# A change to a kernel

A Trainium2 kernel in raw Bass. Each change is traced through the code before it is run; then its result is given, and at the end why.

## The inputs

The reference program's inputs, by name, type and shape:

~~~text
L0_attn_x: float32 [8, 1024, 256]
L0_attn_Wq: float32 [256, 256]
L0_attn_bq: float32 [256]
L0_attn_Wk: float32 [256, 256]
L0_attn_bk: float32 [256]
L0_attn_Wv: float32 [256, 256]
L0_attn_bv: float32 [256]
L0_attn_Wo: float32 [256, 256]
L0_attn_bo: float32 [256]
L0_attn_g1: float32 [256]
L0_attn_b1: float32 [256]
L0_attn_W1: float32 [256, 1024]
L0_attn_c1: float32 [1024]
L0_attn_W2: float32 [1024, 256]
L0_attn_c2: float32 [256]
L0_attn_g2: float32 [256]
L0_attn_b2: float32 [256]
L0_ffn_gate_w: float32 [8, 256]
L0_ffn_expert_w: float32 [8, 256, 256]
~~~

## The kernel

This version passes the check below. Parts that the changes do not touch are left out, as marked.

~~~python
from contextlib import ExitStack
import concourse.bass as bass
from concourse import mybir
from concourse.alu_op_type import AluOpType as ALU
ACT = mybir.ActivationFunctionType
F32 = mybir.dt.float32
F16 = mybir.dt.float16
BF16 = mybir.dt.bfloat16
AX = mybir.AxisListType
P = 128
W = 64
HD = 16
WS = 16.0
# ... lines 14 to 21 stand in the diff
    def __init__(self, sem, per, credit=0):
        self.sem, self.per, self.credit = sem, per, credit
    def at(self, b, k):
        return b * self.per + (k + self.credit)
def build(nc, x, Wq, bq_c, Wk, bk_c, Wv, bv, Wo, bo, g1_c, b1, W1, c1_c, W2, c2, g2, b2, gateT, expT, b1_c, g1_row, out):
    NB, S, D = x.shape
    F = W1.shape[1]
    E = gateT.shape[1]
    H = D // HD
    T = S // P
    DC = D // P
    FC = F // P
    HALF = S // 2
    TH = T // 2
    G = H // 4
    STEPS = G * T
# ... lines 38 to 44 stand in the diff
    QW = 4 * W
    KW = 3 * HD
    NT = T + E - 1
    RUN = 3
    EXP_SCALE = HD ** -0.5 / (WS * WS)
    VW = 32
    x_v = x.rearrange("b (t p) d -> b p t d", p=P)
    out_v = out.rearrange("b (t p) d -> b p t d", p=P)
    res_dram = nc.dram_tensor("res_dram", (NB, P, T, D), F32, kind="Internal").ap()
    pair_dram = nc.dram_tensor("pair_dram", (2, 2, 4, 2, 3, HD, S), F16, kind="Internal").ap()
# ... lines 55 to 62 stand in the diff
    def tiles_at(t):
        return range(max(0, 2 * t - (2 * T - NT)), 2 * t + 2 - (2 * T - NT))
    with ExitStack() as ctx:
        def sb(name, shape, dt):
            return ctx.enter_context(nc.sbuf_tensor(name, shape, dt))
        def count(name, per, credit=0):
            return Count(ctx.enter_context(nc.semaphore(name)), per, credit)
# ... lines 70 to 72 left out
        ones16 = sb("ones16", [P, P], F16)
        wqk_h, wqk_l = sb("wqk_h", [P, DC, 2 * D], F16), sb("wqk_l", [P, DC, 2 * D], F16)
        wvg_h, wvg_l = sb("wvg_h", [P, DC, D + E], F16), sb("wvg_l", [P, DC, D + E], F16)
# ... lines 76 to 82 left out
        bc = sb("bc", [P, 6, D], F32)
        iota8 = sb("iota8", [P, E], F32)
        before = sb("before", [P, P], F16)
# ... lines 86 to 88 left out
        neghalf = sb("neghalf", [P, T], F32)
# ... lines 90 to 93 left out
        tr_h, tr_l = sb("tr_h", [P, DC, S], F16), sb("tr_l", [P, DC, S], F16)
# ... lines 95 to 99 left out
        v_a = sb("v_a", [P, T, H, VW], F32)
# ... lines 101 to 103 left out
        sc = sb("sc", [P, T, E], F32)
# ... lines 105 to 107 left out
        oh16 = sb("oh16", [P, T + 1, E], F16)
# ... lines 109 to 115 left out
        st = sb("st", [P, 3, T, 6], F32)
        mv = sb("mv", [P, 3, T, 2], F32)
        ve = sb("ve", [P, 3, T], F32)
        rs = sb("rs", [P, 3, T], F32)
        nm = sb("nm", [P, 2, T], F32)
# ... lines 121 to 129 left out
        xs_h, xs_l = (pool2[:, (T + 2 + i) * D:(T + 3 + i) * D].bitcast(F16).rearrange("p (s c q) -> p s c q", s=2, c=DC) for i in range(2))
        xs = xn[:, 0:2 * RUN, :]
        ys = xn[:, 2 * RUN:T, :]
        attn = g32[:, 0, :].rearrange("p (s d) -> p s d", s=2)
# ... lines 134 to 140 stand in the diff
        prep = count("prep", 0)
        pprep = count("pprep", 0)
        prep_mm = count("prep_mm", 0)
# ... lines 144 to 148 left out
        v_ps, v_ev = count("v_ps", T), count("v_ev", 2 * T)
        onehot = count("onehot", 6)
        kept = count("kept", 1)
        rank_ps, route = count("rank_ps", 1), count("route", 12)
# ... lines 153 to 158 left out
        res_p = count("res_p", 3 * T)
        xs_fill = count("xs_fill", 0)
        stack = [count(f"stack{i}", 16 * 4) for i in range(2)]
# ... lines 162 to 174 stand in the diff
        f_ps, bn2, ag2, ve2, rs2, f1 = (count(n, T) for n in ("f_ps", "bn2", "ag2", "ve2", "rs2", "f1"))
        r2 = count("r2", T, credit=1)
        f2 = count("f2", T, credit=TH + 1)
        passed = ctx.enter_context(nc.semaphore("passed"))
# ... lines 179 to 188 left out
        def _(sp):
# ... lines 190 to 250 left out
            def sorted_tiles(b, x_next=True):
                load_sorted(b, 0)
                load_sorted(b, 1)
                for i in range(NT):
                    if i % RUN == RUN - 1 and i // RUN + 2 < NT // RUN:
# ... lines 256 to 264 stand in the diff
            def load_res(b):
                sp.wait_ge(res_st.sem, res_st.at(b, 16))
                sp.sem_inc(passed, 1)
                sp.wait_ge(out_st.sem, out_st.at(b, 0))
                sp.dma_start(res_r[:, :, :], res_dram[b]).then_inc(res_in.sem, 16)
            def max_rows_out(b, g):
                sp.wait_ge(mT_ev.sem, mT_ev.at(b, g + 1))
                sp.dma_start(max_dram[g].rearrange("h (t c) -> (h t) c", t=T), mT[:, g, :]).then_inc(mx_st.sem, 16)
            def max_rows_in(b, g):
                sp.wait_ge(mx_st.sem, mx_st.at(b, 16 * (g + 1)))
# ... lines 275 to 281 stand in the diff
            def store_out(b):
                sp.wait_ge(f2.sem, f2.at(b, T))
# ... lines 284 to 317 left out
        def _(pool):
# ... lines 319 to 324 left out
            def rstd(b, i, veps, rsd, t=None):
                if t is None:
                    pool.wait_ge(veps.sem, veps.at(b, 1))
                    nc.gpsimd.tensor_tensor(rs[:, i, :], ve[:, i, :], neghalf[:, :], ALU.pow).then_inc(rsd.sem, 1)
                else:
# ... lines 330 to 335 stand in the diff
                                         base=0, pattern=[[-1, P]], channel_multiplier=1))
            rstd(0, 0, ve0, rs0)
            step(nc.gpsimd.iota(iota8[:, :], pattern=[[1, E]], base=-E, channel_multiplier=0, allow_small_or_imprecise_dtypes=True))
# ... lines 339 to 431 left out
            def add_fetched(b):
                pool.wait_ge(res_in.sem, res_in.at(b, 16))
                pool.sem_inc(passed, 1)
                pool.wait_ge(y_in.sem, y_in.at(b, 16 * T))
                for t in range(T):
                    nc.gpsimd.tensor_tensor(res_r[:, t, :], res_r[:, t, :], x_sb[:, t, :], ALU.add).then_inc(res_y.sem, 1)
            def turn(b, last):
                if not last:
                    rstd(b + 1, 0, ve0, rs0)
                for k in range(STEPS):
                    band(b, k)
# ... lines 443 to 449 stand in the diff
                if not last:
# ... lines 451 to 466 left out
        def _(dve):
# ... lines 468 to 531 left out
            def xn_low(b, u):
                hf, c = divmod(u, DC)
                dve.wait_ge(xT_h.sem, xT_h.at(b, u + 1))
                s = slice(hf * HALF, hf * HALF + HALF)
                nc.vector.tensor_tensor(tr_l[:, c, s], MB[u % 2][:, :], tr_h[:, c, s], ALU.subtract).then_inc(xT_l.sem, 1)
            def n1_low(b, u):
                hf, c = divmod(u, DC)
                dve.wait_ge(nT_h.sem, nT_h.at(b, u + 1))
                s = slice(hf * HALF, hf * HALF + HALF)
                nc.vector.tensor_tensor(tr_l[:, c, s], MB[u % 2][:, :], tr_h[:, c, s], ALU.subtract).then_inc(nT_l.sem, 1)
            def qk_low(b, u):
                o, hf = u % 4 // 2 * 2 + u // 4, u % 2
                dve.wait_ge(qk_hi.sem, qk_hi.at(b, u + 1))
# ... lines 545 to 563 stand in the diff
                dve.wait_ge(onehot.sem, onehot.at(b, 1))
                nc.vector.tensor_tensor(oh[:, :, :], sc[:, :, :], mx8[:, 0, :].unsqueeze(2).broadcast_to([P, T, E]),
                                        ALU.is_ge).then_inc(onehot.sem, 1)
                dve.wait_ge(onehot.sem, onehot.at(b, 2))
                iota_b = iota8[:, :].unsqueeze(1).broadcast_to([P, T, E])
                nc.vector.tensor_tensor(oh2[:, 0:T, :], oh[:, :, :], iota_b, ALU.mult).then_inc(onehot.sem, 1)
                dve.wait_ge(onehot.sem, onehot.at(b, 3))
                nc.vector.tensor_reduce(mx8[:, 1, :], oh2[:, 0:T, :], AX.X, ALU.min).then_inc(onehot.sem, 1)
                dve.wait_ge(onehot.sem, onehot.at(b, 4))
                nc.vector.tensor_tensor(oh[:, :, :], iota_b, mx8[:, 1, :].unsqueeze(2).broadcast_to([P, T, E]),
# ... lines 574 to 580 stand in the diff
                                             full[:, :].unsqueeze(1).broadcast_to([P, E, E]), ALU.is_gt).then_inc(route.sem, 1)
                dve.wait_ge(route.sem, route.at(b, 1))
                nc.vector.tensor_reduce(tiles[:, 0, :], cnt, AX.X, ALU.add).then_inc(route.sem, 1)
                dve.wait_ge(route.sem, route.at(b, 2))
                nc.vector.tensor_tensor(cnt, tiles[:, 0:1, :].broadcast_to([P, E, E]), upto[:, :, :], ALU.mult).then_inc(route.sem, 1)
                dve.wait_ge(route.sem, route.at(b, 3))
                nc.vector.tensor_reduce(tiles[:, 1, :], cnt, AX.X, ALU.add).then_inc(route.sem, 1)
                dve.wait_ge(route.sem, route.at(b, 4))
                nc.vector.tensor_tensor(tiles[:, 2, :], tiles[:, 1, :], tiles[:, 0, :], ALU.subtract).then_inc(route.sem, 1)
            def routing_positions(b):
                dve.wait_ge(route.sem, route.at(b, 5))
                nc.vector.scalar_tensor_tensor(out=oh2[:, 0:T, :], in0=tiles[:, 2:3, :].broadcast_to([P, T, E]), scalar=float(P),
                                                    in1=ranked[:, 0:T, :], op0=ALU.mult, op1=ALU.add).then_inc(route.sem, 1)
                dve.wait_ge(route.sem, route.at(b, 6))
                nc.vector.tensor_tensor(oh2[:, 0:T, :], oh2[:, 0:T, :], oh[:, :, :], ALU.mult).then_inc(route.sem, 1)
                dve.wait_ge(route.sem, route.at(b, 7))
                nc.vector.tensor_reduce(posf[:, :], oh2[:, 0:T, :], AX.X, ALU.add).then_inc(route.sem, 1)
                dve.wait_ge(route.sem, route.at(b, 8))
                nc.vector.tensor_copy(pos[:, :], posf[:, :]).then_inc(route.sem, 1)
# ... lines 600 to 612 left out
            def maxima(b, j):
                g, t = divmod(j, T)
                for n, par in enumerate((1, 0)):
                    dve.wait_ge(S_ps.sem, S_ps.at(b, 2 * j + n + 1))
                    dve.sem_inc(passed, 1)
                    nc.vector.tensor_reduce(m_sb[:, 4 * g + par:4 * g + 4:2, t],
                                            SB[par][:, 0:2 * WIN].rearrange("p (h c) -> p h c", h=2), AX.X, ALU.max).then_inc(mx.sem, 1)
            def max_cols(b, g):
                dve.wait_ge(mT_ps.sem, mT_ps.at(b, g + 1))
                nc.vector.tensor_scalar(mT[:, g, :], XB[g][0:4 * T, 0:P], -1.0 / KONE, None,
                                        ALU.mult).then_inc(mT_ev.sem, 1)
# ... lines 624 to 627 left out
            def normalize(b, t):
                dve.wait_ge(t1_ps.sem, t1_ps.at(b, t + 1))
                o = MB[t % 2][:, :].rearrange("p (h w) -> p h w", h=H)
                nc.vector.reciprocal(rec[:, t, :], o[:, :, HD]).then_inc(rc.sem, 1)
# ... lines 632 to 634 left out
                nc.vector.tensor_tensor(attn[:, t % 2, :].rearrange("p (h d) -> p h d", h=H), o[:, :, 0:HD],
                                        rec[:, t, :].unsqueeze(2).broadcast_to([P, H, HD]), ALU.mult).then_inc(att.sem, 1)
            def b_sum(b, t):
                dve.wait_ge(wo_ps.sem, wo_ps.at(b, t + 1))
# ... lines 639 to 662 stand in the diff
                                               op0=ALU.mult, op1=ALU.add).then_inc(r2.sem, 1)
# ... lines 664 to 666 left out
                dve.sem_inc(passed, 1)
                nc.vector.bn_aggr(mv[:, 2, t, :], st[:, 2, t, :]).then_inc(ag2.sem, 1)
                dve.wait_ge(ag2.sem, ag2.at(b, t + 1))
                nc.vector.tensor_scalar(ve[:, 2, t:t + 1], mv[:, 2, t, 1:2], EPS, None, ALU.add).then_inc(ve2.sem, 1)
            def f_out(b, t):
                nc.vector.scalar_tensor_tensor(out=n1[:, t, :], in0=n1[:, t, :], scalar=mv[:, 2, t, 0:1],
                                               in1=bc[:, 2, :], op0=ALU.subtract, op1=ALU.mult).then_inc(f1.sem, 1)
                dve.wait_ge(f1.sem, f1.at(b, t + 1))
                dve.sem_inc(passed, 1)
                dve.wait_ge(rs2.sem, rs2.at(b, t + 1))
                nc.vector.scalar_tensor_tensor(out=res_r[:, t, :], in0=n1[:, t, :], scalar=rs[:, 2, t:t + 1],
                                               in1=res_r[:, t, :], op0=ALU.mult, op1=ALU.add).then_inc(f2.sem, 1)
            def gelu_low(b, u):
                hf, c = divmod(u, FC)
# ... lines 681 to 700 stand in the diff
                dve.sem_inc(passed, 1)
                for t in range(T):
                    for i in tiles_at(t):
                        if not last:
# ... lines 705 to 712 stand in the diff
                        for i in range(2 * (t - TH), 2 * (t - TH) + 2):
# ... lines 714 to 716 left out
                if b < NB - 2:
# ... lines 718 to 725 stand in the diff
                        band(b, k)
                    if XN_AT <= k < XN_AT + TH and not last:
# ... lines 728 to 731 left out
                    if not last:
# ... lines 733 to 743 stand in the diff
            assert done == N_PREP_Z
# ... lines 745 to 751 left out
                xn_low(0, u)
# ... lines 753 to 759 stand in the diff
            routing_positions(0)
# ... lines 761 to 766 left out
            for j in range(LEAD - T):
                maxima(0, j)
# ... lines 769 to 776 stand in the diff
            c1_stage(1)
            assert done == N_PREP, done
# ... lines 779 to 783 left out
        def _(act):
# ... lines 785 to 793 left out
            def weights_b():
# ... lines 795 to 797 left out
                high(w2_h[:, :, :], SW2)
# ... lines 799 to 812 stand in the diff
                nc.scalar.activation(qk_h[:, o, hf * HALF:hf * HALF + HALF], QB[u % 2][:, :], ACT.Identity,
                                     bias=bqk[:, o:o + 1]).then_inc(qk_hi.sem, 1)
            def xs_high(b, i):
                act.wait_ge(xs_ps.sem, xs_ps.at(b, i + 1))
                nc.scalar.activation(xs_h[:, i % 2, :, :], TB[i % 2][:, 0:D].rearrange("p (c q) -> p c q", c=DC),
                                     ACT.Copy).then_inc(xs_hi.sem, 1)
# ... lines 819 to 837 left out
            def gelu_high(b, u):
                hf, c = divmod(u, FC)
# ... lines 840 to 845 left out
            def turn(b, last):
# ... lines 847 to 860 left out
                for t in range(T):
                    act.wait_ge(t2_ps.sem, t2_ps.at(b, t + 1))
                    if t >= 2:
# ... lines 864 to 876 stand in the diff
                    act.wait_ge(u_ps.sem, u_ps.at(b, u + 1))
                    if u >= 2:
                        act.wait_ge(g_lo.sem, g_lo.at(b, u - 1))
                    nc.scalar.activation(g32[:, u % 2, :], TB[u % 2][:, :], ACT.Gelu_apprx_tanh, bias=c1c[:, c:c + 1],
                                         scale=1.0 / WS).then_inc(gel.sem, 1)
                gelu_high(b, 2 * FC - 1)
                if not last:
                    act.wait_ge(g_lo.sem, g_lo.at(b, 2 * FC))
# ... lines 885 to 907 left out
        def _(pe):
            pe.sem_inc(f2.sem, f2.credit)
            pe.sem_inc(r2.sem, r2.credit)
            def b1_w1():
                pe.wait_ge(wb_in.sem, 16 * N_WB)
                for f in range(FC):
                    for c in range(DC):
                        mm = nc.tensor.matmul(MB[0][:, f:f + 1], SW1[:, c, f * P:f * P + P], cols[:, 1, c:c + 1],
                                              start=(c == 0), stop=(c == DC - 1))
                mm.then_inc(prep_mm.sem, 1)
            def triple(dst, lh, ll, rh, rl, start, stop):
                n = len(lh)
                for c in range(n):
                    nc.tensor.matmul(dst, lh[c], rh[c], start=start and c == 0, stop=False)
                    nc.tensor.matmul(dst, lh[c], rl[c], start=False, stop=False)
                for c in range(n):
                    mm = nc.tensor.matmul(dst, ll[c], rh[c], start=False, stop=stop and c == n - 1)
                return mm
            def transposes(src, u, ps):
                hf, c = divmod(u, DC)
                for tt in range(TH):
                    mm = nc.tensor.transpose(MB[u % 2][:, tt * P:tt * P + P], src[:, hf * TH + tt, c * P:c * P + P], ident[:, :])
# ... lines 930 to 937 left out
            def qk_third(b, u, part):
                o, hf = u % 4 // 2 * 2 + u // 4, u % 2
# ... lines 940 to 942 left out
                if part == 0:
# ... lines 944 to 947 left out
                    if u == 0 and b:
                        pe.wait_ge(mT_ev.sem, mT_ev.at(b - 1, 3))
                if part < 2:
                    nc.tensor.matmul(dst, wqk_h[:, part, f], tr_h[:, part, s], start=part == 0, stop=False)
                    nc.tensor.matmul(dst, wqk_h[:, part, f], tr_l[:, part, s], start=False, stop=False)
# ... lines 953 to 979 stand in the diff
            def sorted_transposes(b, i):
# ... lines 981 to 985 left out
                for c in range(DC):
                    mm = nc.tensor.transpose(TB[i % 2][:, c * P:c * P + P], xs[:, i % (2 * RUN), c * P:c * P + P], ident[:, :])
                mm.then_inc(xs_ps.sem, 1)
            def sorted_expert(b, i):
# ... lines 990 to 996 left out
                mm = triple(TB[i % 2][:, 0:D], [xs_h[:, i % 2, c, :] for c in range(DC)], [xs_l[:, i % 2, c, :] for c in range(DC)],
# ... lines 998 to 1016 left out
                return nc.tensor.matmul(dst, ident16[r, :], band, start=False, stop=True, skip_group_check=True)
# ... lines 1018 to 1024 stand in the diff
                if j == 2 * T and par == 1:
                    pe.wait_ge(stack[1].sem, stack[1].at(b, 64))
                    pe.sem_inc(passed, 1)
                if not first or u >= 2:
                    pe.wait_ge(mx.sem, mx.at(b, u - 1))
                    pe.sem_inc(passed, 1)
            def scores(b, j, first=False):
                for par in (1, 0):
                    scores_wait(b, j, par, first)
                t = j % T
                for i in range(2):
                    for n in range(2):
                        for par in (1, 0):
                            score_mm(SB[par], n, j, par, i)
                for n in range(2):
                    for par in (1, 0):
                        mm = mask_mm(SB[par], n, t, par)
                        if n == 1:
                            mm.then_inc(S_ps.sem, 1)
            def scores_half(b, j, par):
# ... lines 1045 to 1048 left out
                for n in range(2):
                    mm = mask_mm(SB[par], n, j % T, par)
                mm.then_inc(S_ps.sem, 1)
            def max_cols(b, g):
                pe.wait_ge(mx.sem, mx.at(b, 2 * T * (g + 1)))
                if g == 2 and b < NB - 1:
                    pe.wait_ge(xT_l.sem, xT_l.at(b + 1, 3))
                nc.tensor.transpose(XB[g][0:4 * T, 0:P], m_sb[:, 4 * g:4 * g + 4, :].rearrange("p h t -> p (h t)"),
                                    ident[:, :]).then_inc(mT_ps.sem, 1)
            def scores_t(b, k, par):
                g, t = divmod(k, T)
                u = 2 * k + par
                if k == 0 and par == 0:
# ... lines 1062 to 1068 stand in the diff
                    pe.sem_inc(passed, 1)
                for i in range(2):
                    mm = score_t_mm(TB[par], k, par, i)
                mm.then_inc(ST_ps.sem, 1)
            def values(b, k):
# ... lines 1074 to 1087 left out
                for hf in range(2):
# ... lines 1089 to 1091 left out
                    first = t == 0 if hf == 0 else t == TH - 1
                    last = t == TH if hf == 0 else t == T - 1
                    for hl in range(4):
                        q0 = a - (t * P - W)
                        mm = nc.tensor.matmul(OB[hf][32 * hl:32 * hl + 32, a - hf * HALF:z - hf * HALF],
                                              v_a[:, t, 4 * g + hl, :], prob[:, (k + 2) % 3, hl, q0:q0 + z - a],
# ... lines 1098 to 1103 stand in the diff
                        if t % TH == 0:
                            pe.wait_ge(oT_ev.sem, oT_ev.at(b, 2 * G - 1 + t // TH))
                        if t == 0:
                            if last:
                                pe.wait_ge(mT_ev.sem, mT_ev.at(b, G))
                            else:
                                pe.wait_ge(qk_lo.sem, qk_lo.at(b + 1, 8))
                        if t >= 2:
                            pe.wait_ge(att.sem, att.at(b, t - 1))
# ... lines 1113 to 1118 stand in the diff
                        if t >= 2:
                            pe.wait_ge(aT_ev.sem, aT_ev.at(b, t - 1))
                        for c in range(DC):
                            mm = nc.tensor.transpose(TB[t % 2][:, c * P:c * P + P], attn[:, t % 2, c * P:c * P + P], ident[:, :])
                        mm.then_inc(t2_ps.sem, 1)
                    if s >= 4:
                        t = s - 4
                        pe.wait_ge(aT_ev.sem, aT_ev.at(b, t + 1))
                        if t >= 2:
                            pe.wait_ge(r1.sem, r1.at(b, t - 1))
                        for c in range(DC):
                            mm = nc.tensor.matmul(OB[t % 2][:, 0:D], aT[:, t % 2, c, :], wo[:, c, :], start=(c == 0), stop=(c == DC - 1))
                        mm.then_inc(wo_ps.sem, 1)
            def n1_transposes(b, u, last=False):
                if u % DC == 0:
                    pe.wait_ge(n1_rdy.sem, n1_rdy.at(b, TH * (u // DC) + TH))
                if u >= 2:
                    pe.wait_ge(nT_l.sem, nT_l.at(b, u - 1))
                transposes(n1, u, nT_ps)
            def w1_unit(b, u, last):
                hf, f = divmod(u, FC)
# ... lines 1140 to 1147 stand in the diff
                            [tr_h[:, c, s] for c in range(DC)], [tr_l[:, c, s] for c in range(DC)], True, True)
                mm.then_inc(u_ps.sem, 1)
            def w2_tile(b, t, last):
                hf = t // TH
# ... lines 1152 to 1173 stand in the diff
                            if i == 0:
                                pe.wait_ge(gel.sem, gel.at(b, 2 * FC))
                            sorted_transposes(b + 1, i)
                    w2_tile(b, t, last)
                    for i in tiles_at(t):
# ... lines 1179 to 1191 stand in the diff
                        if not last:
                            for third in list(thirds_at(k))[par:par + 1]:
                                qk_third(b + 1, *divmod(third, 3))
                        if 1 <= k and k - 1 + LEAD < STEPS:
                            scores_half(b, k - 1 + LEAD, 1 - par)
                    if XT_AT <= k < XT_AT + 4 and not last:
                        xn_transposes(b + 1, k - XT_AT)
# ... lines 1199 to 1206 stand in the diff
                xn_transposes(0, u, first=True)
            pe.wait_ge(prep.sem, N_PREP_A)
# ... lines 1209 to 1215 stand in the diff
            ranks(0, first=True)
            pe.wait_ge(prep.sem, N_PREP_EX)
            for j in range(LEAD - T):
                scores(0, j, first=True)
# ... lines 1220 to 1227 stand in the diff
            pe.wait_ge(prep.sem, N_PREP)
            for b in range(NB - 1):
# ... lines 1230 to 1237 left out
def kernel(**inputs):
# ... lines 1239 to 1244 left out
    def add(name, a):
# ... lines 1246 to 1266 left out
~~~

## The check

Each version is built for the chip and then run in the instruction-level simulator with its race detector on. The run must end, and the outputs must be finite and agree with the reference within bounds. A version can fail by a data race, a semaphore race, a deadlock, NaN or inf, wrong values, a read of memory that it has not written, or a refusal by the build. The simulator fills memory that was never written with NaN and refuses most reads of bytes that still belong to an earlier tile.

## Change 1, to the kernel above

~~~diff
--- before.py
+++ after.py
@@ -14,8 +14,8 @@
 KONE = 256.0
 NEG = -1.0e30
 EPS = 1e-5
-LEAD = 14
-MAX_AT = 4
+LEAD = 18
+MAX_AT = {10: 2, 16: 3}
 ROUTE_POS = 9
 LAG = 2
 class Count:
@@ -38,7 +38,7 @@
     SHARED = range(22, 28)
     XN_AT = 2
     XT_AT = XN_AT + 4
-    QK_AT = T + MAX_AT
+    QK_AT = T + 4
     RES_AT = XN_AT + 4
     assert XT_AT + 4 <= QK_AT
     WIN = 3 * W
@@ -55,8 +55,8 @@
     xs_dram = nc.dram_tensor("xs_dram", (NT * P, D), F32, kind="Internal").ap()
     ys_dram = nc.dram_tensor("ys_dram", (NT * P, D), F32, kind="Internal").ap()
     max_dram = nc.dram_tensor("max_dram", (G, 4, S), F16, kind="Internal").ap()
-    W1_STEPS = range(5, 2 * FC, 2)
-    assert len(W1_STEPS) + T == LEAD
+    W1_STEPS = range(1, 2 * FC, 2)
+    assert 2 + len(W1_STEPS) + T == LEAD
     def thirds_at(k):
         n = STEPS - QK_AT
         return range(max(0, k - QK_AT) * 24 // n, max(0, k + 1 - QK_AT) * 24 // n) if k < STEPS else range(0)
@@ -134,7 +134,7 @@
         aT = g32[:, 1, :].rearrange("p (s c q) -> p s c q", s=2, c=DC)
         bank = [ctx.enter_context(nc.psum_tensor(f"bank{i}", [P, 512], F32)) for i in range(8)]
         SB, TB, OB, MB = bank[0:2], bank[2:4], bank[4:6], bank[6:8]
-        QB, VB = MB, OB + TB
+        QB, VB = MB, SB
         XB = [MB[0], MB[1], MB[0], SB[1]]
         wa_in, wb_in = count("wa_in", 0), count("wb_in", 0)
         prep_hi = count("prep_hi", 0)
@@ -162,13 +162,14 @@
         pair_st = [count(f"pair_st{i}", 16 * 6) for i in range(2)]
         res_st, res_in, out_st = count("res_st", 16), count("res_in", 16), count("out_st", 16, credit=1)
         S_ps, mx = count("S_ps", 2 * STEPS), count("mx", 2 * STEPS)
-        mT_ps, mT_ev, mrow = count("mT_ps", G), count("mT_ev", G), count("mrow", 32 * G)
+        mT_ps, mT_ev = count("mT_ps", G), count("mT_ev", G)
+        mrow = [count(f"mrow{i}", 32 * G // 2) for i in range(2)]
         mx_st = count("mx_st", 16 * G)
         ST_ps, ex_done, masked, pv = (count(n, k) for n, k in (("ST_ps", 2 * STEPS), ("exp_done", 2 * STEPS), ("masked", 2 * STEPS - len(SHARED)), ("pv", STEPS)))
         masked_v = count("masked_v", len(SHARED))
         oT_ev = count("oT_ev", 2 * G)
         t1_ps, rc, att, t2_ps, aT_ev, wo_ps = (count(n, T) for n in ("t1_ps", "rc", "att", "t2_ps", "aT_ev", "wo_ps"))
-        r1, bn1, ag1, ve1, rs1, nm1, n1_rdy = (count(n, k) for n, k in (("r1", T), ("bn1", T), ("ag1", T), ("ve1", 1), ("rs1", 1), ("nm1", 1), ("n1_rdy", T)))
+        r1, bn1, ag1, ve1, rs1, nm1, n1_rdy = (count(n, k) for n, k in (("r1", T), ("bn1", T), ("ag1", T), ("ve1", 2), ("rs1", 2), ("nm1", 2), ("n1_rdy", T)))
         nT_ps, nT_h, nT_l = count("nT_ps", 4), count("nT_h", 4), count("nT_l", 4)
         u_ps, gel, g_hi, g_lo = (count(n, 2 * FC) for n in ("u_ps", "gel", "g_hi", "g_lo"))
         h_rdy = count("h_rdy", 2 * T)
@@ -256,9 +257,9 @@
                         load_sorted(b, i // RUN + 2)
                     sp.wait_ge(y_ev.sem, y_ev.at(b, i + 1))
                     sp.dma_start(ys_dram[i * P:i * P + P, :], ys[:, i % 2, :]).then_inc(y_st[i % 2].sem, 16)
-                    if i == 6:
+                    if i == 3:
                         max_rows_out(b, 0)
-                    if i == 8:
+                    if i == 5:
                         max_rows_in(b, 0)
                     if i == 2 and x_next:
                         load_x(b + 1)
@@ -275,7 +276,7 @@
                 for a in range(2):
                     r = W * a + 3 * HD
                     sp.dma_start(q_s[r:r + 1, 4 * g + a:4 * g + 4:2, W:W + S],
-                                 max_dram[g:g + 1, a::2, :]).then_inc(mrow.sem, 16)
+                                 max_dram[g:g + 1, a::2, :]).then_inc(mrow[g % 2].sem, 16)
             def max_rows(b, g):
                 max_rows_out(b, g)
                 max_rows_in(b, g)
@@ -330,6 +331,10 @@
                     pool.wait_ge(veps.sem, veps.at(b, t + 1))
                     nc.gpsimd.tensor_tensor(rs[:, i, t:t + 1], ve[:, i, t:t + 1], neghalf[:, 0:1],
                                             ALU.pow).then_inc(rsd.sem, 1)
+            def rstd_half(b, hf):
+                s = slice(hf * TH, hf * TH + TH)
+                pool.wait_ge(ve1.sem, ve1.at(b, hf + 1))
+                nc.gpsimd.tensor_tensor(rs[:, 1, s], ve[:, 1, s], neghalf[:, 0:TH], ALU.pow).then_inc(rs1.sem, 1)
             step(nc.gpsimd.memset(ident[:, :], 0.0))
             step(nc.gpsimd.memset(neghalf[:, :], -0.5))
             step(nc.gpsimd.affine_select(out=ident[:, :], in_=ident[:, :], compare_op=ALU.not_equal, fill=1.0,
@@ -443,7 +448,8 @@
                     if RES_AT <= k < RES_AT + 2 * T and not last:
                         residual_tile(b + 1, k - RES_AT)
                 fetch(b, last)
-                rstd(b, 1, ve1, rs1)
+                for hf in range(2):
+                    rstd_half(b, hf)
                 if not last:
                     residual_attn(b + 1)
                 add_fetched(b)
@@ -545,19 +551,13 @@
                 s = slice(hf * HALF, hf * HALF + HALF)
                 nc.vector.scalar_tensor_tensor(out=qk_l[:, o, s], in0=QB[u % 2][:, :], scalar=bqk[:, o:o + 1],
                                                in1=qk_h[:, o, s], op0=ALU.add, op1=ALU.subtract).then_inc(qk_lo.sem, 1)
-            def c2_stage(b, first=False):
-                for t in range(T):
-                    if t == 2 and not first:
-                        nm1_stage(b - 1)
-                    dve.wait_ge(v_ps.sem, v_ps.at(b, t + 1))
-                    nc.vector.scalar_tensor_tensor(
-                        out=v_a[:, t, :, 0:HD], in0=VB[t % 4][:, 0:D].rearrange("p (h d) -> p h d", h=H),
-                        scalar=1.0 / WS, in1=bc[:, 1, :].rearrange("p (h d) -> p h d", h=H),
-                        op0=ALU.mult, op1=ALU.add).then_inc(v_ev.sem, 1)
-                    nc.vector.tensor_copy(sc[:, t, :], VB[t % 4][:, D:D + E]).then_inc(v_ev.sem, 1)
-                    if t == T - 2 and not first:
-                        for u in range(2):
-                            n1_low(b - 1, u)
+            def v_out(b, t):
+                dve.wait_ge(v_ps.sem, v_ps.at(b, t + 1))
+                nc.vector.scalar_tensor_tensor(
+                    out=v_a[:, t, :, 0:HD], in0=VB[t % 2][:, 0:D].rearrange("p (h d) -> p h d", h=H),
+                    scalar=1.0 / WS, in1=bc[:, 1, :].rearrange("p (h d) -> p h d", h=H),
+                    op0=ALU.mult, op1=ALU.add).then_inc(v_ev.sem, 1)
+                nc.vector.tensor_copy(sc[:, t, :], VB[t % 2][:, D:D + E]).then_inc(v_ev.sem, 1)
             def one_hot(b):
                 dve.wait_ge(v_ev.sem, v_ev.at(b, 2 * T))
                 nc.vector.tensor_reduce(mx8[:, 0, :], sc[:, :, :], AX.X, ALU.max).then_inc(onehot.sem, 1)
@@ -574,7 +574,7 @@
                                         ALU.is_equal).then_inc(onehot.sem, 1)
                 dve.wait_ge(onehot.sem, onehot.at(b, 5))
                 nc.vector.tensor_copy(oh16[:, 0:T, :], oh[:, :, :]).then_inc(onehot.sem, 1)
-            ranked = SB[0][:, 0:(T + 1) * E].rearrange("p (t e) -> p t e", e=E)
+            ranked = OB[0][:, 0:(T + 1) * E].rearrange("p (t e) -> p t e", e=E)
             def routing_tiles(b):
                 dve.wait_ge(rank_ps.sem, rank_ps.at(b, 1))
                 nc.vector.tensor_tensor(cnt, ranked[:, T, :].unsqueeze(2).broadcast_to([P, E, E]),
@@ -639,24 +639,36 @@
                 nc.vector.tensor_tensor(n1[:, t, :], OB[t % 2][:, 0:D], xnbo[:, t, :], ALU.add).then_inc(r1.sem, 1)
                 dve.wait_ge(r1.sem, r1.at(b, t + 1))
                 bn(b, 1, t, n1[:, t, :], bn1, t)
-            def b_stage(b):
+            def n1_stats(b, hf):
+                dve.wait_ge(bn1.sem, bn1.at(b, hf * TH + TH))
+                dve.sem_inc(passed, 1)
+                for t in range(hf * TH, hf * TH + TH):
+                    nc.vector.bn_aggr(mv[:, 1, t, :], st[:, 1, t, :]).then_inc(ag1.sem, 1)
+                dve.wait_ge(ag1.sem, ag1.at(b, hf * TH + TH))
+                s = slice(hf * TH, hf * TH + TH)
+                nc.vector.tensor_scalar(ve[:, 1, s], mv[:, 1, s, 1], EPS, None, ALU.add).then_inc(ve1.sem, 1)
+            def n1_shift(b, hf):
+                s = slice(hf * TH, hf * TH + TH)
+                dve.wait_ge(rs1.sem, rs1.at(b, hf + 1))
+                nc.vector.scalar_tensor_tensor(out=nm[:, 1, s], in0=mv[:, 1, s, 0], scalar=-1.0, in1=rs[:, 1, s],
+                                               op0=ALU.mult, op1=ALU.mult).then_inc(nm1.sem, 1)
+            def b_stage(b, last):
                 dve.wait_ge(res_p.sem, res_p.at(b, 3 * T))
                 dve.sem_inc(passed, 1)
                 for s in range(T + 4):
                     if s < T:
                         normalize(b, s)
+                        if not last:
+                            v_out(b + 1, s)
                     if s >= 4:
                         b_sum(b, s - 4)
-                dve.wait_ge(bn1.sem, bn1.at(b, T))
-                dve.sem_inc(passed, 1)
-                for t in range(T):
-                    nc.vector.bn_aggr(mv[:, 1, t, :], st[:, 1, t, :]).then_inc(ag1.sem, 1)
-                dve.wait_ge(ag1.sem, ag1.at(b, T))
-                nc.vector.tensor_scalar(ve[:, 1, :], mv[:, 1, :, 1], EPS, None, ALU.add).then_inc(ve1.sem, 1)
-            def nm1_stage(b):
-                dve.wait_ge(rs1.sem, rs1.at(b, 1))
-                nc.vector.scalar_tensor_tensor(out=nm[:, 1, :], in0=mv[:, 1, :, 0], scalar=-1.0, in1=rs[:, 1, :],
-                                               op0=ALU.mult, op1=ALU.mult).then_inc(nm1.sem, 1)
+                    if s == T - 1:
+                        n1_stats(b, 0)
+                n1_stats(b, 1)
+                n1_shift(b, 0)
+                if not last:
+                    one_hot(b + 1)
+                n1_shift(b, 1)
             def f_stats(b, t):
                 dve.wait_ge(f_ps.sem, f_ps.at(b, t + 1))
                 nc.vector.scalar_tensor_tensor(out=n1[:, t, :], in0=OB[t % 2][:, 0:D], scalar=1.0 / WS, in1=n1[:, t, :],
@@ -681,20 +693,22 @@
                 dve.wait_ge(g_hi.sem, g_hi.at(b, u + 1))
                 nc.vector.tensor_tensor(gL[hf][:, c, :], g32[:, u % 2, :], gH[hf][:, c, :], ALU.subtract).then_inc(g_lo.sem, 1)
             def d_stage(b, last):
-                for u in range(0 if last else 2, 4):
+                for u in range(2):
                     n1_low(b, u)
                 if not last:
-                    one_hot(b + 1)
+                    maxima(b + 1, 0)
+                    routing_tiles(b + 1)
+                for u in range(2, 4):
+                    n1_low(b, u)
+                if not last:
+                    routing_positions(b + 1)
+                    maxima(b + 1, 1)
                 for u in range(2 * FC):
                     gelu_low(b, u)
                     if u == 0 and not last:
-                        routing_tiles(b + 1)
-                    if u == 1 and not last:
-                        routing_positions(b + 1)
-                    if u == 2 and not last:
                         routing_experts(b + 1)
                     if u in W1_STEPS and not last:
-                        maxima(b + 1, W1_STEPS.index(u))
+                        maxima(b + 1, 2 + W1_STEPS.index(u))
                 dve.wait_ge(res_y.sem, res_y.at(b, T))
                 dve.sem_inc(passed, 1)
                 dve.wait_ge(h_rdy.sem, h_rdy.at(b, 2 * T))
@@ -705,8 +719,8 @@
                             xs_low(b + 1, i)
                     f_stats(b, t)
                     if not last:
-                        if t == 3:
-                            max_cols(b + 1, 0)
+                        if t in (1, 7):
+                            max_cols(b + 1, t // 7)
                         maxima(b + 1, LEAD - T + t)
                     f_out(b, t)
                     if t >= TH and b < NB - 2:
@@ -718,8 +732,8 @@
                     c1_stage(b + 2)
             def turn(b, last):
                 for k in range(STEPS + LAG):
-                    if k % T == MAX_AT and k < 3 * T:
-                        max_cols(b, k // T + 1)
+                    if k in MAX_AT:
+                        max_cols(b, MAX_AT[k])
                     if 1 <= k and k - 1 + LEAD < STEPS:
                         maxima(b, k - 1 + LEAD)
                     if k in SHARED:
@@ -733,11 +747,7 @@
                         for third in thirds_at(k):
                             if third % 3 == 2:
                                 qk_low(b + 1, third // 3)
-                b_stage(b)
-                if last:
-                    nm1_stage(b)
-                else:
-                    c2_stage(b + 1)
+                b_stage(b, last)
                 d_stage(b, last)
             step(nc.vector.memset(v_a[:, :, :, :], 0.0))
             step(nc.vector.memset(k_s[:, :, :].rearrange("p h s -> p (h s)").bitcast(F32), 0.0))
@@ -753,7 +763,8 @@
             for u in range(8):
                 qk_low(0, u)
             dve.wait_ge(pprep.sem, N_PPREP_V)
-            c2_stage(0, first=True)
+            for t in range(T):
+                v_out(0, t)
             dve.wait_ge(pprep.sem, N_PPREP)
             one_hot(0)
             routing_tiles(0)
@@ -769,8 +780,8 @@
             for t in range(T):
                 for i in tiles_at(t):
                     xs_low(0, i)
-                if t == 3:
-                    max_cols(0, 0)
+                if t in (1, 7):
+                    max_cols(0, t // 7)
                 maxima(0, LEAD - T + t)
             for t in range(T):
                 c1_tile(1, t)
@@ -799,14 +810,19 @@
                 act.wait_ge(prep.sem, N_PREP_W1)
                 for c in range(DC):
                     high(w1_h[:, c], SW1[:, c])
-            def n1_tiles(b):
-                for t in range(T):
+            def n1_tiles(b, hf):
+                act.wait_ge(nm1.sem, nm1.at(b, hf + 1))
+                for t in range(hf * TH, hf * TH + TH):
                     nc.scalar.activation(n1[:, t, :], n1[:, t, :], ACT.Identity, bias=nm[:, 1, t:t + 1],
                                          scale=rs[:, 1, t:t + 1]).then_inc(n1_rdy.sem, 1)
             def xn_high(b, u):
                 hf, c = divmod(u, DC)
                 act.wait_ge(xT_ps.sem, xT_ps.at(b, u + 1))
                 nc.scalar.activation(tr_h[:, c, hf * HALF:hf * HALF + HALF], MB[u % 2][:, :], ACT.Copy).then_inc(xT_h.sem, 1)
+            def n1_high(b, u):
+                hf, c = divmod(u, DC)
+                act.wait_ge(nT_ps.sem, nT_ps.at(b, u + 1))
+                nc.scalar.activation(tr_h[:, c, hf * HALF:hf * HALF + HALF], MB[u % 2][:, :], ACT.Copy).then_inc(nT_h.sem, 1)
             def qk_high(b, u):
                 o, hf = u % 4 // 2 * 2 + u // 4, u % 2
                 act.wait_ge(qk_ps.sem, qk_ps.at(b, u + 1))
@@ -864,13 +880,14 @@
                         act.wait_ge(wo_ps.sem, wo_ps.at(b, t - 1))
                     nc.scalar.activation(aT[:, t % 2, :, :], TB[t % 2][:, 0:DC * P].rearrange("p (c q) -> p c q", c=DC),
                                          ACT.Copy).then_inc(aT_ev.sem, 1)
-                act.wait_ge(nm1.sem, nm1.at(b, 1))
-                n1_tiles(b)
-                for u in range(4):
-                    hf, c = divmod(u, DC)
-                    act.wait_ge(nT_ps.sem, nT_ps.at(b, u + 1))
-                    nc.scalar.activation(tr_h[:, c, hf * HALF:hf * HALF + HALF], MB[u % 2][:, :], ACT.Copy).then_inc(nT_h.sem, 1)
+                n1_tiles(b, 0)
+                for u in range(2):
+                    n1_high(b, u)
+                n1_tiles(b, 1)
                 for u in range(2 * FC):
+                    if u == 1:
+                        for i in range(2, 4):
+                            n1_high(b, i)
                     c = u % FC
                     if u:
                         gelu_high(b, u - 1)
@@ -953,27 +970,23 @@
                 else:
                     nc.tensor.matmul(dst, wqk_l[:, 0, f], tr_h[:, 0, s], start=False, stop=False)
                     nc.tensor.matmul(dst, wqk_l[:, 1, f], tr_h[:, 1, s], start=False, stop=True).then_inc(qk_ps.sem, 1)
-            def c2_stage(b, first):
-                for t in range(T):
-                    if t == T - 2 and not first:
-                        for u in range(2):
-                            n1_transposes(b - 1, u)
-                    if t >= 4:
-                        pe.wait_ge(v_ev.sem, v_ev.at(b, 2 * (t - 3)))
-                    elif t < 2 and not first:
-                        pe.wait_ge(r1.sem, r1.at(b - 1, T))
-                    s = slice(t * P, t * P + P)
-                    mm = triple(VB[t % 4][:, 0:D + E], [tr_h[:, c, s] for c in range(DC)], [tr_l[:, c, s] for c in range(DC)],
-                                [wvg_h[:, c] for c in range(DC)], [wvg_l[:, c] for c in range(DC)], True, True)
-                    mm.then_inc(v_ps.sem, 1)
+            def v_tile(b, t, first=False):
+                if t >= 2:
+                    pe.wait_ge(v_ev.sem, v_ev.at(b, 2 * (t - 1)))
+                elif t == 1 and not first:
+                    pe.wait_ge(mT_ev.sem, mT_ev.at(b - 1, G))
+                s = slice(t * P, t * P + P)
+                mm = triple(VB[t % 2][:, 0:D + E], [tr_h[:, c, s] for c in range(DC)], [tr_l[:, c, s] for c in range(DC)],
+                            [wvg_h[:, c] for c in range(DC)], [wvg_l[:, c] for c in range(DC)], True, True)
+                mm.then_inc(v_ps.sem, 1)
             def ranks(b, first=False):
                 pe.wait_ge(onehot.sem, onehot.at(b, 6))
                 if not first:
-                    pe.wait_ge(mx.sem, mx.at(b, 0))
-                nc.tensor.matmul(SB[0][:, 0:(T + 1) * E], before[:, :], oh16[:, :, :].rearrange("p t e -> p (t e)"),
+                    pe.wait_ge(r1.sem, r1.at(b - 1, T))
+                nc.tensor.matmul(OB[0][:, 0:(T + 1) * E], before[:, :], oh16[:, :, :].rearrange("p t e -> p (t e)"),
                                  start=True, stop=True)
                 for t in range(T):
-                    mm = nc.tensor.matmul(SB[0][:, (t + 1) * E:(T + 1) * E], ones16[:, :],
+                    mm = nc.tensor.matmul(OB[0][:, (t + 1) * E:(T + 1) * E], ones16[:, :],
                                           oh16[:, t:t + 1, :].broadcast_to([P, T - t, E]), start=False, stop=True,
                                           skip_group_check=True)
                 mm.then_inc(rank_ps.sem, 1)
@@ -1018,7 +1031,7 @@
             def scores_wait(b, j, par, first=False):
                 u = 2 * j + (1 if par == 0 else 0)
                 if j == 0 and par == 1:
-                    pe.wait_ge(route.sem, route.at(b, 6))
+                    pe.wait_ge(v_ev.sem, v_ev.at(b, 2 * T))
                     pe.sem_inc(passed, 1)
                     pe.wait_ge(stack[0].sem, stack[0].at(b, 64))
                     pe.sem_inc(passed, 1)
@@ -1062,7 +1075,7 @@
                     pe.wait_ge(y_ev.sem, y_ev.at(b, NT))
                     pe.sem_inc(passed, 1)
                 if t == 0 and par == 0:
-                    pe.wait_ge(mrow.sem, mrow.at(b, 32 * (g + 1)))
+                    pe.wait_ge(mrow[g % 2].sem, mrow[g % 2].at(b, 32 * (g // 2 + 1)))
                     pe.sem_inc(passed, 1)
                 if u >= 2:
                     pe.wait_ge(ex_done.sem, ex_done.at(b, u - 1))
@@ -1098,6 +1111,8 @@
                                               start=first, stop=last, skip_group_check=True)
                 mm.then_inc(pv.sem, 1)
             def b_stage(b, last):
+                if not last:
+                    v_tile(b + 1, 0)
                 for s in range(T + 4):
                     if s < T:
                         t = s
@@ -1113,6 +1128,8 @@
                         for g in range(G):
                             mm = nc.tensor.transpose(MB[t % 2][:, g * P:g * P + P], oT[:, g, t * P:t * P + P], ident[:, :])
                         mm.then_inc(t1_ps.sem, 1)
+                        if t + 1 < T and not last:
+                            v_tile(b + 1, t + 1)
                     if 2 <= s < T + 2:
                         t = s - 2
                         pe.wait_ge(att.sem, att.at(b, t + 1))
@@ -1140,8 +1157,6 @@
                 pe.wait_ge(nT_l.sem, nT_l.at(b, DC * hf + DC))
                 if u >= 2:
                     pe.wait_ge(gel.sem, gel.at(b, u - 1))
-                elif not last:
-                    pe.wait_ge(v_ev.sem, v_ev.at(b + 1, 2 * (T - 1 + u)))
                 s = slice(hf * HALF, hf * HALF + HALF)
                 fs = slice(f * P, f * P + P)
                 mm = triple(TB[u % 2][:, :], [w1_h[:, c, fs] for c in range(DC)], [w1_l[:, c, fs] for c in range(DC)],
@@ -1152,22 +1167,29 @@
                 pe.wait_ge(g_lo.sem, g_lo.at(b, FC * (hf + 1)))
                 if t >= 2:
                     pe.wait_ge(r2.sem, r2.at(b, t - 1))
-                elif not last:
-                    pe.wait_ge(v_ev.sem, v_ev.at(b + 1, 2 * T))
+                elif t == 0 and not last:
+                    pe.wait_ge(route.sem, route.at(b + 1, 6))
                 dst = OB[t % 2][:, 0:D]
                 s = slice(t % TH * P, t % TH * P + P)
                 mm = triple(dst, [gH[hf][:, f, s] for f in range(FC)], [gL[hf][:, f, s] for f in range(FC)],
                             [w2_h[:, f] for f in range(FC)], [w2_l[:, f] for f in range(FC)], True, True)
                 mm.then_inc(f_ps.sem, 1)
             def d_stage(b, last):
-                for u in range(0 if last else 2, 4):
+                for u in range(2):
                     n1_transposes(b, u, last)
+                if not last:
+                    scores(b + 1, 0)
                 for u in range(2 * FC):
                     w1_unit(b, u, last)
-                    if u == 1 and not last:
-                        ranks(b + 1)
+                    if u == 0:
+                        if not last:
+                            ranks(b + 1)
+                        for i in range(2, 4):
+                            n1_transposes(b, i, last)
+                        if not last:
+                            scores(b + 1, 1)
                     if u in W1_STEPS and not last:
-                        scores(b + 1, W1_STEPS.index(u))
+                        scores(b + 1, 2 + W1_STEPS.index(u))
                 for t in range(T):
                     for i in tiles_at(t):
                         if not last:
@@ -1179,13 +1201,13 @@
                         if not last:
                             sorted_expert(b + 1, i)
                     if not last:
-                        if t == 3:
-                            max_cols(b + 1, 0)
+                        if t in (1, 7):
+                            max_cols(b + 1, t // 7)
                         scores(b + 1, LEAD - T + t)
             def turn(b, last):
                 for k in range(STEPS + LAG):
-                    if k % T == MAX_AT and k < 3 * T:
-                        max_cols(b, k // T + 1)
+                    if k in MAX_AT:
+                        max_cols(b, MAX_AT[k])
                     for par in range(2):
                         if k < STEPS:
                             scores_t(b, k, par)
@@ -1199,8 +1221,6 @@
                     if k >= LAG:
                         values(b, k - LAG)
                 b_stage(b, last)
-                if not last:
-                    c2_stage(b + 1, False)
                 d_stage(b, last)
             pe.wait_ge(pprep.sem, 3)
             for u in range(4):
@@ -1209,7 +1229,8 @@
             for u in range(8):
                 for part in range(3):
                     qk_third(0, u, part)
-            c2_stage(0, True)
+            for t in range(T):
+                v_tile(0, t, first=True)
             pe.wait_ge(qk_lo.sem, qk_lo.at(0, 8))
             b1_w1()
             pe.wait_ge(pprep.sem, N_PPREP)
@@ -1220,8 +1241,8 @@
             for t in range(T):
                 for i in tiles_at(t):
                     sorted_transposes(0, i)
-                if t == 3:
-                    max_cols(0, 0)
+                if t in (1, 7):
+                    max_cols(0, t // 7)
                 scores(0, LEAD - T + t, first=True)
                 for i in tiles_at(t):
                     sorted_expert(0, i)
~~~

### Trace

1. Hunks in order.
- LEAD goes 14→18; MAX_AT becomes {10:2, 16:3}; QK_AT stays T+4.
- W1_STEPS is range(1, 2FC, 2).
- VB moves from OB+TB to SB.
- `mrow` becomes two semaphores. ve1, rs1 and nm1 count 2 per batch.
- SP: group 0 rows leave at i=3 and come in at i=5.
- Pool: `rstd_half`.
- DVE: `v_out`, `ranked` in OB[0], `n1_stats`/`n1_shift`, one_hot inside b_stage, a new order in d_stage.
- ACT: n1 in halves.
- PE: `v_tile` inside b_stage, ranks in OB[0], waits moved, scores 0 and 1 earlier, max_cols at t=1 and t=7.

2. Sizes. MB[u%2][:, :] holds HALF=512, so S=1024, T=8, TH=4. XB has four entries, so G=4, H=16, D=256, DC=2, STEPS=32. The old assert 6+8=14 gives 2·FC=16. The new one is 2+8+8=18. NT=15 with E=8. All counts agree.

3. Is SB[0] free for v_tile(b+1,0)? The last scores step is j=31 at k=14. PE then passes max_cols(b,3) at k=16, which waits `mx.at(b, 64)`, so all maxima have been read. SB[1] also holds group 3's transpose; v_tile 1 waits `mT_ev.at(b-1, G)`. For t≥2, `v_ev.at(b, 2*(t-1))` needs both reads of tile t-2. Closed.

4. v_a is overwritten by v_out(b+1,·). Its readers are values(b,·), all issued on PE before v_tile 0. MATMULs complete in program order, so v_ps implies those reads are finished. tr_h is read by v_tile up to t=7 (issued at s=6). ACT overwrites it only after nT_ps, raised by later PE work.

5. Can b_stage cycle? PE at step t issues t1(t), then v_tile(t+1), which waits on v_out(t-1), then t2(t-2). DVE at step t does normalize(t), then v_out(t), whose v_ps was raised at PE step t-1. At t=2, v_tile 3 waits v_ev 4, which is DVE step 1. At t=6, PE waits r1≥1 from b_sum(0) at DVE step 4, whose wo_ps came at PE step 4. At s=7, n1_stats(0) waits bn1≥4, and b_sum(3) has just run. No cycle.

6. Half statistics. ve1 rises to 2b+1, then 2b+2; Pool waits on each and writes disjoint columns of rs. n1_shift(0) waits rs1 at 1, n1_shift(1) at 2. ACT waits nm1 hf+1 before each half. Pool's residual_attn still follows the second half, so all b_sum reads of xnbo precede it. `neghalf[:, 0:TH]` matches the [P,4] operands.

7. OB[0] for ranks. Its previous reader is b_sum, and `r1.at(b-1, T)` covers it. The last printed reader of `ranked` is the scalar_tensor_tensor that brings route to 6, and w2_tile 0 waits `route.at(b + 1, 6)`. OB[1] for w2_tile 1 is covered by the same r1 wait in ranks. In the last batch, g_lo≥8 comes from DVE after b_sum.

8. TB[0] and TB[1] for w1_unit 0 and 1 lost their v_ev waits. VB no longer includes TB. The earlier reader is ACT's aT copy; PE waited `aT_ev.at(b, t + 1)` up to t=7. Closed. attn and aT share g32, but gelu writes it only after u_ps, later on PE than those reads.

9. d_stage order. PE: n1T 0,1; scores 0; w1 0; ranks; n1T 2,3; scores 1; w1 1; scores 2. Scores 0 waits v_ev 16, which frees SB. w1 0 waits nT_l 2; DVE does n1_low 0,1 first. DVE then runs maxima 0 and routing_tiles (rank_ps follows w1 0). ACT runs gelu 0 (u_ps 1), then n1_high 2,3. DVE's n1_low 2,3 and maxima 1 follow, then gelu_low 0.
PE's scores 1 waits mx 2 = maxima 0. Scores 2 waits mx 4 = maxima 1. Scores 3 at u=3 waits mx 6 = maxima 2, after gelu_low 1, whose g_hi ACT gives before needing u_ps 3. The last, u=15, calls index 9 after index 8, on the same pattern.

10. one_hot(b+1) comes before n1_shift(1). It waits v_ev 16, raised by DVE itself. n1T 2 needs n1_rdy 8, thus nm1 2; that is behind one_hot only, not behind ranks. No cycle.

11. max_cols. Group 0 at t=1 needs j≤7; maxima to j=10 are done. Group 1 at t=7 needs j≤15; done to 16. Group 2 at k=10 needs j≤23; done to 26. Group 3 at k=16: all done at k=14. MB[0] and MB[1] in d_stage are free: w1_unit with hf=1 waits nT_l 4.
Group 2 waits `xT_l.at(b + 1, 3)`. PE issues xn transposes at k=6..9. DVE's xn_low calls in the turn are left out; if one of the first three sat at k≥10 it would lock, but transposes end at 9.

12. mrow. Group 0 raises mrow[0] by 32 and group 2 by another 32; at() is 64b+32 and 64b+64. Group 2 is sent after mT_ev 3, at k=10, later than PE's group 0 wait at k=0. Group 3 likewise follows the group 1 wait at k=8. No foreign increment can meet either wait. mx_st for group 0 is read at i=5, before group 1 goes out.

13. SP at i=3 waits mT_ev 1. Tiles 3 and 4 belong to t=2, after max_cols at t=1. No block.

14. Scores j=16 now falls at d_stage t=6 and waits `stack[1].at(b, 64)`; before, it came at k=3 of the turn. If SP issued that load only after sorted_tiles, which needs y_ev of tiles from t=7, the engines would lock. The SP lines are left out. The load needs qk unit 7 and the end of scores_t, both over before b_stage, so nothing printed prevents its arrival.

15. pos is rewritten by routing_positions(b+1) somewhat earlier. Pool runs fetch before both halves. Between the old and the new place no removed wait concerns y_in.

16. Weighing. No printed line gives a race or cycle. The riskiest access is v_tile into SB, closed by the mx 64 wait in max_cols(b,3) and by mT_ev G. The remaining risk is step 14's hidden SP order, a deadlock. The forecast is a pass.

Verdict before the run: it passes the check (chance of passing: 74 in 100).

### Result

The version passed the check. It also gave the right result on a Trainium2 chip.

## Why change 1 passed

A near version failed with a semaphore race:

~~~text
SemaphoreRace: SP (I-165) increments semaphore 150:mrow from 32 to 48 and is not ordered after PE (I-12334)'s wait for it >= 32, which can be met by SP (I-140) (incremented it to 16), SP (I-141) (incremented it to 32) and also by SP (I-141) (incremented it to 32) and this update: on hardware the wait may pass after either.
~~~

From that version to this one:

~~~diff
--- before.py
+++ after.py
@@ -163,5 +163,6 @@
         res_st, res_in, out_st = count("res_st", 16), count("res_in", 16), count("out_st", 16, credit=1)
         S_ps, mx = count("S_ps", 2 * STEPS), count("mx", 2 * STEPS)
-        mT_ps, mT_ev, mrow = count("mT_ps", G), count("mT_ev", G), count("mrow", 32 * G)
+        mT_ps, mT_ev = count("mT_ps", G), count("mT_ev", G)
+        mrow = [count(f"mrow{i}", 32 * G // 2) for i in range(2)]
         mx_st = count("mx_st", 16 * G)
         ST_ps, ex_done, masked, pv = (count(n, k) for n, k in (("ST_ps", 2 * STEPS), ("exp_done", 2 * STEPS), ("masked", 2 * STEPS - len(SHARED)), ("pv", STEPS)))
@@ -276,5 +277,5 @@
                     r = W * a + 3 * HD
                     sp.dma_start(q_s[r:r + 1, 4 * g + a:4 * g + 4:2, W:W + S],
-                                 max_dram[g:g + 1, a::2, :]).then_inc(mrow.sem, 16)
+                                 max_dram[g:g + 1, a::2, :]).then_inc(mrow[g % 2].sem, 16)
             def max_rows(b, g):
                 max_rows_out(b, g)
@@ -1075,5 +1076,5 @@
                     pe.sem_inc(passed, 1)
                 if t == 0 and par == 0:
-                    pe.wait_ge(mrow.sem, mrow.at(b, 32 * (g + 1)))
+                    pe.wait_ge(mrow[g % 2].sem, mrow[g % 2].at(b, 32 * (g // 2 + 1)))
                     pe.sem_inc(passed, 1)
                 if u >= 2:
~~~

The place that could most easily break is the row hand-off from SP's DMAs to `scores_t`. In the kernel before the change, `max_cols(b, 1)` ran at k=4, after PE's group 0 wait at k=0, and SP's `mT_ev` wait therefore ordered group 1's loads behind that wait. Now `if t in (1, 7): max_cols(b + 1, t // 7)` (and its batch 0 copy) produces group 1 before the turn starts, so nothing holds its loads behind the group 0 wait or behind the increments which that wait counts.

With one `mrow`, this is the near version's message: I-140 and I-141 bring it to 32 (likely group 0), and I-165 (likely group 1's first load) brings it to 48, ordered neither after PE's wait for 32 nor after the increments that this wait counts. The rule comes from the message. The Trainium skill's DMA page gives the danger: a DMA runs on up to 16 engines that finish independently, so another transfer in flight on the same semaphore can fill the count.

`mrow[g % 2]` separates groups 0 and 1. Group 2 returns to `mrow[0]` only after `mT_ev.at(b, 3)`, produced at k=10, after the k=0 wait. Group 3 follows k=16, after the k=8 wait. The next batch's groups 0 and 1 come from `max_cols(b + 1, t // 7)` in the current batch's d_stage, after the waits at k=16 and k=24. Targets are 64b+32 and 64b+64.

The trace in hindsight. Step 12 decided it: it recounts both targets and places group 2 after the k=0 wait and group 3 after the k=8 wait. It leaves unsaid that group 1's loads can now go out before PE's wait at k=0, with nothing ordering them after group 0's increments either, which is why the split is needed, and it does not spell out the batch crossing, which holds too. Steps 11, 14 and 15 rest partly on left-out lines: the `xn_low` calls, SP's `stack[1]` load and Pool's `fetch`. The pass settles the deadlock doubts of steps 11 and 14 for the simulated run, and the chip run also ended with the right result. Step 16 names `v_tile` into SB as the riskiest access; the near run shows a failure at `mrow` instead.

To carry over. When a change produces one group's data before the consumer's wait for the previous group, check whether both groups' DMAs increment one semaphore. If they are split by parity, check that each reuse, including across batches, follows the earlier wait or the increments that it counted.
